# A change to a kernel

A Trainium2 kernel in raw Bass. Each change is traced through the code before it is run; then its result is given, and at the end why.

## The inputs

From the reference program:

~~~python
kernel_name = 'mk_cond_resid_d2_seqx_r4_212a3d'
~~~

The reference program's inputs, by name, type and shape:

~~~text
x: float32 [64, 64, 512]
cond_2048: float32 [64, 512]
L0_cond_W_ih: float32 [512, 1536]
L0_cond_W_hh: float32 [512, 1536]
L0_cond_b_ih: float32 [1536]
L0_cond_b_hh: float32 [1536]
L1_cond_coupling: float32 [512, 512]
L1_cond_bias: float32 [512]
~~~

## The kernel

This version passes the check below. Parts that the changes do not touch are left out, as marked.

~~~python
from contextlib import ExitStack
import concourse.bass as bass
from concourse import mybir
P = 128
F32 = mybir.dt.float32
F16 = mybir.dt.float16
BF16 = mybir.dt.bfloat16
I32 = mybir.dt.int32
ALU = mybir.AluOpType
ACT = mybir.ActivationFunctionType
AX = mybir.AxisListType
RED_MAX = bass.bass_isa.ReduceOp.max
DT = 0.01
EPSILON = 0.08
ALPHA = 0.7
BETA = 0.8
CLAMP = 20.0
HALF = DT / 2
DRIFT = HALF * EPSILON
B_STEP = DRIFT * BETA
STAGE_DT = (HALF, HALF, DT, DT / 6)
OWN = (1.0 + HALF, HALF, DT, 1.0 / 3 + DT / 6)
B_MAX = BETA * CLAMP - ALPHA
B_MIN = -BETA * CLAMP - ALPHA
CHUNK = 4
SLOTS = 4
X_SLOTS = 12
PIECES = 2
MAG_WHH, MAG_COND, MAG_CPL = 0, 1, 2
AHEAD = 9
SIZES_AHEAD = 14
TANH_SCALE = 2.0 ** 15
def gru_rk4_kernel(nc, x_in, cond_in, wih_in, whh_in, cpl_in, bih_in, bhh_in, bias_in, out):
    T, _, _ = x_in.shape
    K = 4
    B = 64
    KB = K * B
    M3 = 12
    assert T % CHUNK == 0 and T >= 4 * CHUNK
# ... lines 40 to 45 stand in the diff
            return ctx.enter_context(nc.sbuf_tensor(name, shape, dt))
        def bank(name):
            return ctx.enter_context(nc.psum_tensor(name, [P, 512], F32))
        def sem(name):
            return ctx.enter_context(nc.semaphore(name))
        wih_hi = sb("wih_hi", [P, K, 1536], F16)
        wih_lo = sb("wih_lo", [P, K, 1536], F16)
        whh_hi = sb("whh_hi", [P, K, 1536], F16)
        whh_lo = sb("whh_lo", [P, K, 1536], F16)
        cpl_hi = sb("cpl_hi", [P, K, 512], F16)
        cpl_lo = sb("cpl_lo", [P, K, 512], F16)
        whh_raw = sb("whh_raw", [P, K * 1536])
        cpl_raw = sb("cpl_raw", [P, K * 512])
        gi = [sb(f"gi{i}", [P, M3, CHUNK, B]) for i in range(2)]
        ring = sb("ring", [P, SLOTS, KB])
        xs_raw = sb("xs_raw", [P, X_SLOTS, KB])
        xs_hi = [sb(f"xs_hi{i}", [P, CHUNK, K, B], F16) for i in range(2)]
        xs_lo = [sb(f"xs_lo{i}", [P, CHUNK, K, B], F16) for i in range(2)]
        xs_scaled = sb("xs_scaled", [P, 2, KB])
        ones = sb("ones", [P, P], BF16)
# ... lines 66 to 68 left out
        gi_unscale = sb("gi_unscale", [P, T // CHUNK])
        wih_sizes = sb("wih_sizes", [P, K], BF16)
        wih_pow2 = sb("wih_pow2", [P, 1])
        wih_scale = sb("wih_scale", [P, 1])
        bih = sb("bih", [P, M3])
        bhh = sb("bhh", [P, M3])
        gi_bias = sb("gi_bias", [P, M3])
# ... lines 76 to 78 left out
        mags = sb("mags", [P, 3])
        allmags = sb("allmags", [P, 3])
        pow2 = sb("pow2", [P, 3])
        scale = sb("scale", [P, 3])
# ... lines 83 to 89 left out
        th_hi = sb("th_hi", [P, KB], F16)
        th_lo = sb("th_lo", [P, KB], F16)
        cube = sb("cube", [P, KB])
# ... lines 93 to 95 left out
        b_state = sb("b_state", [P, KB])
# ... lines 97 to 101 left out
        e1 = sb("e1", [P, KB])
        h = sb("h", [P, KB])
        h_hi = sb("h_hi", [P, KB], F16)
        h_lo = sb("h_lo", [P, KB], F16)
        rz = sb("rz", [P, 2 * KB])
        n_in = sb("n_in", [P, KB])
        n_gate = sb("n_gate", [P, KB])
        h_minus_n = sb("h_minus_n", [P, KB])
# ... lines 110 to 115 stand in the diff
        ps_gi = [bank(f"ps_gi{i}") for i in range(PIECES)]
        ps_act = bank("ps_act")
        ps_own = bank("ps_own")
# ... lines 119 to 129 stand in the diff
        stored = [sem(f"stored{i}") for i in range(SLOTS)]
        wih_hi_ready = sem("wih_hi_ready")
        wih_lo_ready = sem("wih_lo_ready")
        mags_ready = sem("mags_ready")
        allmags_ready = sem("allmags_ready")
        consts_ready = sem("consts_ready")
        max_steps = sem("max_steps")
        whh_scaling = sem("whh_scaling")
        cpl_scaling = sem("cpl_scaling")
        whh_hi_ready = sem("whh_hi_ready")
        whh_lo_ready = sem("whh_lo_ready")
        cpl_hi_ready = sem("cpl_hi_ready")
        cpl_lo_ready = sem("cpl_lo_ready")
        gi_bias_ready = sem("gi_bias_ready")
        n_bias_ready = sem("n_bias_ready")
        xs_hi_ready = sem("xs_hi_ready")
        xs_lo_ready = sem("xs_lo_ready")
        xs_scaled_ready = sem("xs_scaled_ready")
        ones_ready = sem("ones_ready")
        x_size_ready = sem("x_size_ready")
        wih_size_ready = sem("wih_size_ready")
        size_summed = sem("size_summed")
        x_scaling = sem("x_scaling")
# ... lines 153 to 159 stand in the diff
        n_summed = sem("n_summed")
        rz_ready = sem("rz_ready")
        n_rh_ready = sem("n_rh_ready")
        n_in_ready = sem("n_in_ready")
# ... lines 164 to 182 left out
        th_hi_ready = sem("th_hi_ready")
        th_lo_ready = sem("th_lo_ready")
        sq_ready = sem("sq_ready")
        cube_ready = sem("cube_ready")
# ... lines 187 to 196 left out
        def wait(eng, s, value):
            if value > 0:
                eng.wait_ge(s, value)
        def rounds(u):
            return 16 * (u // SLOTS + 1)
        def x_slot(u):
            return (u - SLOTS) % X_SLOTS
        def x_rounds(u):
            return 16 * ((u - SLOTS) // X_SLOTS + 1)
        def sums_of(c):
            return c + 1 if c == 0 else c + 2
        def sizes_chunk(t):
            if t == 0:
# ... lines 210 to 221 stand in the diff
            return (t + AHEAD,) if t + AHEAD < T else ()
        def projects(t):
            return 1 <= t and first_piece(t) < LAST_PIECE
        def first_piece(t):
            return FIRST_PIECES + 3 * (t - 1)
# ... lines 227 to 248 stand in the diff
                if before < 2 * CHUNK:
                    sp.wait_ge(xs_lo_ready, before + 1)
                else:
                    sp.wait_ge(xs_scaled_ready, before - 2 * CHUNK + 1)
                sp.dma_start(xs_raw[:, x_slot(u), :], x_in[u, :, :]).then_inc(xs_loaded[x_slot(u)], 16)
            for u in range(SLOTS + X_SLOTS, 2 * CHUNK + X_SLOTS):
                refill_xs(u)
            def step(t):
# ... lines 257 to 259 left out
                if 1 <= t <= T - SLOTS:
                    slot = (t - 1) % SLOTS
                    sp.wait_ge(stored[slot], rounds(t - 1))
                    sp.dma_start(ring[:, slot, :], x_in[t - 1 + SLOTS, :, :]).then_inc(x_loaded[slot], 16)
                sp.wait_ge(out_ready, t + 1)
                sp.dma_start(out[t, :, :], ring[:, t % SLOTS, :]).then_inc(stored[t % SLOTS], 16)
# ... lines 266 to 270 left out
        def _(pe):
            def product(ps, cols, w_hi, w_lo, w_cols, v_hi, v_lo, done, first=0, end=None, before_lo=None):
                count = 3 * cols * K
                for n in range(first, count if end is None else end):
                    part, r = divmod(n, cols * K)
# ... lines 276 to 306 left out
            def sum_over_partitions(sums, sizes, count):
                for i in range(count):
                    mm = nc.tensor.matmul(sums, ones[:, :], sizes[:, i:i + 1], start=False, stop=(i == count - 1),
                                          skip_group_check=True)
                mm.then_inc(size_summed, 1)
            def sum_x_sizes(c, sums):
                pe.wait_ge(x_size_ready, CHUNK * (c + 1))
                sum_over_partitions(sums, x_sizes[:, CHUNK * c:CHUNK * (c + 1)], CHUNK)
            def project(first, lo, hi):
                for n in range(lo, hi):
                    i, r = divmod(n, 3 * K)
                    k, part = divmod(r, 3)
# ... lines 319 to 380 stand in the diff
                more_gates = t + 2 < T
                more_pieces = projects(t)
                first = first_piece(t)
                coupling(t, 0)
# ... lines 385 to 390 stand in the diff
                    project(first, 0, 18)
                coupling(t, 1)
                if t == 0:
                    project(M3 + 2, 0, 4 * 3 * K)
                if more_pieces:
                    project(first, 18, 36)
# ... lines 397 to 406 left out
        def _(act):
            def split_x_hi(u):
                c, half = u // CHUNK, u // CHUNK % 2
                if u < SLOTS:
                    act.wait_ge(x_loaded[u], 16)
                    src = ring[:, u, :]
                else:
                    act.wait_ge(xs_loaded[x_slot(u)], x_rounds(u))
                    src = xs_raw[:, x_slot(u), :]
                act.wait_ge(x_scaling, 4 * c + 3)
                if u >= 2 * CHUNK:
                    act.wait_ge(gi_summed, M3 * (c - 1))
                nc.scalar.activation(xs_hi[half][:, u % CHUNK, :, :].rearrange("p k b -> p (k b)"), src, ACT.Copy,
                                     scale=x_scale[:, c:c + 1]).then_inc(xs_hi_ready, 1)
                if u >= 2 * CHUNK:
                    if u >= 2 * CHUNK + 2:
                        act.wait_ge(xs_lo_ready, u - 1)
                    nc.scalar.activation(xs_scaled[:, u % 2, :], src, ACT.Copy,
                                         scale=x_scale[:, c:c + 1]).then_inc(xs_scaled_ready, 1)
            def store_gi(g):
                act.wait_ge(gi_summed, g + 1)
# ... lines 428 to 443 stand in the diff
                nc.scalar.activation(rz[:, :], ps_rz[:, :], ACT.Tanh, scale=half_unscale[:, 0:1]).then_inc(rz_ready, 1)
            def split_h_hi(u):
                act.wait_ge(h_ready, u + 1)
                nc.scalar.activation(h_hi[:, :], h[:, :], ACT.Copy, scale=scale[:, MAG_COND:MAG_COND + 1]).then_inc(h_hi_ready, 1)
            def gate_n(u):
                act.wait_ge(n_in_ready, u + 1)
                nc.scalar.activation(n_gate[:, :], n_in[:, :], ACT.Tanh).then_inc(n_gate_ready, 1)
            def gate_z(u):
                act.wait_ge(rz_ready, u + 1)
                wait(act, z_part_ready, u)
                nc.scalar.activation(z_gate[:, :], rz[:, KB:2 * KB], ACT.Identity, bias=half[:, 0:1],
                                     scale=0.5).then_inc(z_gate_ready, 1)
            def sum_sizes(dst, src, scratch):
                nc.scalar.activation(scratch, src, ACT.Abs, accum_out=dst).then_inc(sums_ready, 1)
            def seed_e1(u):
                act.wait_ge(e1_raw_ready, u + 1)
                nc.scalar.activation(ps_rk[0][:, 0:KB], e1_raw[:, :], ACT.Copy, scale=rk_scale[:, 0:1]).then_inc(e1_seeded, 1)
            def scale_e1(u):
                act.wait_ge(e1_raw_ready, u + 1)
                nc.scalar.activation(e1[:, :], e1_raw[:, :], ACT.Copy, scale=rk_scale[:, 0:1]).then_inc(e1_ready, 1)
            def keep_b(t):
                wait(act, b_ready, t)
                nc.scalar.activation(b_kept[:, :], b_state[:, :], ACT.Copy, scale=1.0 - B_STEP / 3).then_inc(b_kept_ready, 1)
            def tanh(t, s):
                wait(act, q_ready, 4 * t + s)
                nc.scalar.activation(th, q[:, s, :], ACT.Tanh).then_inc(th_ready, 1)
            def tanh_hi(t, s):
                act.wait_ge(th_ready, 4 * t + s + 1)
                nc.scalar.activation(th_hi[:, :], th, ACT.Copy, scale=TANH_SCALE).then_inc(th_hi_ready, 1)
            def square(t, s):
                nc.scalar.activation(sq, q[:, s, :], ACT.Square,
                                     scale=(STAGE_DT[s] / 3) ** 0.5).then_inc(sq_ready, 1)
            def split_whh_hi(k):
                nc.scalar.activation(whh_hi[:, k, :], whh_raw[:, k * 1536:(k + 1) * 1536], ACT.Copy,
                                     scale=scale[:, MAG_WHH:MAG_WHH + 1]).then_inc(whh_hi_ready, 1)
# ... lines 479 to 484 stand in the diff
            for k in range(K):
                raw = gi[k // 2][:, :, :, :].rearrange("p m j b -> p (m j b)")
                nc.scalar.activation(wih_hi[:, k, :], raw[:, k % 2 * 1536:(k % 2 + 1) * 1536], ACT.Copy,
                                     scale=wih_scale[:, 0:1]).then_inc(wih_hi_ready, 1)
# ... lines 489 to 536 stand in the diff
                more_pieces = projects(t)
                first = first_piece(t)
                if t > 0:
                    tanh(t, 0)
                    tanh_hi(t, 0)
                    square(t, 0)
                if more_cells:
                    gate_rz(t + 1)
                if more_gates:
                    seed_rz(t + 2)
                tanh(t, 1)
                tanh_hi(t, 1)
                square(t, 1)
                if more_cells:
                    gate_n(t + 1)
# ... lines 552 to 557 stand in the diff
                    store_gi(M3 + 2)
                    store_gi(M3 + 3)
                tanh(t, 2)
                tanh_hi(t, 2)
                square(t, 2)
                if more_cells:
                    split_h_hi(t + 1)
# ... lines 565 to 584 left out
        def _(dve):
            def fma(dst, a, c, b, done, op1=ALU.add):
                nc.vector.scalar_tensor_tensor(out=dst, in0=a, scalar=c, in1=b, op0=ALU.mult, op1=op1).then_inc(done, 1)
            def tt(dst, a, b, op, done):
                nc.vector.tensor_tensor(dst, a, b, op).then_inc(done, 1)
            def cell_n_rh(u):
                dve.wait_ge(n_summed, u + 1)
                dve.wait_ge(rz_ready, u + 1)
                nc.vector.scalar_tensor_tensor(out=part, in0=rz[:, 0:KB], scalar=1.0, in1=ps_n[:, 0:KB],
# ... lines 594 to 600 stand in the diff
                dve.wait_ge(h_minus_n_ready, u + 1)
                nc.vector.scalar_tensor_tensor(out=z_part[:, :], in0=rz[:, KB:2 * KB], scalar=1.0, in1=h_minus_n[:, :],
                                               op0=ALU.add, op1=ALU.mult).then_inc(z_part_ready, 1)
            def cell_h(u):
                dve.wait_ge(z_part_ready, u + 1)
                fma(h[:, :], z_part[:, :], 0.5, n_gate[:, :], h_ready)
# ... lines 607 to 612 stand in the diff
                    src = ring[:, u, :]
                else:
                    dve.wait_ge(xs_loaded[x_slot(u)], x_rounds(u))
                    src = xs_raw[:, x_slot(u), :]
                largest(x_sizes[:, u:u + 1], src, x_size_ready)
            def scale_x(c, i):
                power = x_pow2[:, c:c + 1]
                sums = ps_own[:, 0:1] if c == 1 else size_sums[:, c:c + 1]
                if i == 0:
                    dve.wait_ge(size_summed, sums_of(c))
                    nc.vector.tensor_scalar(power, sums, 2.0 ** -60, 2.0 ** -14, op0=ALU.max,
                                            op1=ALU.mult).then_inc(x_scaling, 1)
                elif i == 1:
                    dve.wait_ge(x_scaling, 4 * c + 1)
                    nc.vector.tensor_scalar(power.bitcast(I32), power.bitcast(I32), 0x7F800000, None,
                                            op0=ALU.bitwise_and).then_inc(x_scaling, 1)
                elif i == 2:
                    dve.wait_ge(x_scaling, 4 * c + 2)
                    nc.vector.reciprocal(x_scale[:, c:c + 1], power).then_inc(x_scaling, 1)
                else:
                    dve.wait_ge(wih_scaling, 2)
                    nc.vector.tensor_tensor(gi_unscale[:, c:c + 1], power, wih_pow2[:, :], ALU.mult).then_inc(x_scaling, 1)
            def split_x_lo(u):
                c, half = u // CHUNK, u // CHUNK % 2
                dve.wait_ge(xs_hi_ready, u + 1)
                src = ring[:, u, :] if u < SLOTS else xs_raw[:, x_slot(u), :]
                fma(xs_lo[half][:, u % CHUNK, :, :].rearrange("p k b -> p (k b)"), src, x_scale[:, c:c + 1],
                    xs_hi[half][:, u % CHUNK, :, :].rearrange("p k b -> p (k b)"), xs_lo_ready, ALU.subtract)
            def largest(dst, src, done):
                nc.vector.tensor_reduce(dst, src, AX.X, ALU.max, apply_absolute_value=True).then_inc(done, 1)
            def powers(lo, hi, done):
                nc.vector.tensor_scalar(pow2[:, lo:hi].bitcast(I32), mags[:, lo:hi].bitcast(I32), 0x7F800000, None,
                                        op0=ALU.bitwise_and).then_inc(done, 1)
                dve.wait_ge(done, 3 if hi - lo > 1 else 2)
                nc.vector.tensor_scalar(pow2[:, lo:hi], pow2[:, lo:hi], 2.0 ** -14, None, op0=ALU.mult).then_inc(done, 1)
                dve.wait_ge(done, 4 if hi - lo > 1 else 3)
                nc.vector.reciprocal(scale[:, lo:hi], pow2[:, lo:hi]).then_inc(done, 1)
# ... lines 650 to 670 stand in the diff
            dve.wait_ge(wih_scaling, 1)
            nc.vector.tensor_scalar(wih_pow2[:, :].bitcast(I32), wih_pow2[:, :].bitcast(I32), 0x7F800000, None,
# ... lines 673 to 695 stand in the diff
            nc.vector.tensor_scalar(mags[:, MAG_COND:MAG_COND + 1], allmags[:, MAG_COND:MAG_COND + 1], 1.0, None,
                                    op0=ALU.max).then_inc(whh_scaling, 1)
            dve.wait_ge(whh_scaling, 2)
            powers(MAG_WHH, MAG_COND + 1, whh_scaling)
            dve.wait_ge(whh_scaling, 5)
            nc.vector.tensor_tensor(gh_scale[:, :], scale[:, MAG_WHH:MAG_WHH + 1], scale[:, MAG_COND:MAG_COND + 1],
                                    ALU.mult).then_inc(whh_scaling, 1)
            nc.vector.tensor_tensor(half_unscale[:, :], pow2[:, MAG_WHH:MAG_WHH + 1], pow2[:, MAG_COND:MAG_COND + 1],
# ... lines 704 to 727 stand in the diff
            dve.wait_ge(cpl_scaling, 1)
            powers(MAG_CPL, MAG_CPL + 1, cpl_scaling)
            dve.wait_ge(cpl_scaling, 4)
            nc.vector.tensor_scalar(rk_scale[:, :], scale[:, MAG_CPL:MAG_CPL + 1], TANH_SCALE, None,
                                    op0=ALU.mult).then_inc(cpl_scaling, 1)
            for s in range(4):
                nc.vector.tensor_scalar(rk_unscale[:, s:s + 1], pow2[:, MAG_CPL:MAG_CPL + 1], STAGE_DT[s] / TANH_SCALE, None,
                                        op0=ALU.mult).then_inc(cpl_scaling, 1)
            dve.wait_ge(cpl_scaling, 5)
# ... lines 737 to 756 stand in the diff
                    tt(base[:, :], q[:, 0, :], part, ALU.subtract, base_ready)
                else:
                    dve.wait_ge(q_sum_ready, t + 1)
                    fma(base[:, :], q_sum[:, :], 1.0 / 3, part, base_ready, ALU.subtract)
            def stage_q(t, s):
                dve.wait_ge(rk_summed, 4 * t + s + 1)
                if s == 0:
                    dve.wait_ge(cube_ready, 4 * t + 1)
# ... lines 765 to 807 left out
            def end_q_sum(t):
                dve.wait_ge(q_step_ready, t + 1)
                dve.wait_ge(q_ready, 4 * t + 2)
                fma(q_sum[:, :], q[:, 2, :], 2.0, q_step[:, :], q_sum_ready)
            def end_b(t):
                dve.wait_ge(b_sum_ready, 3 * t + 3)
                dve.wait_ge(q_ready, 4 * t + 3)
                fma(b_raw[:, :], q[:, 3, :], B_STEP / 3, y_b, b_raw_ready)
# ... lines 816 to 845 stand in the diff
                    stage_y(t, 0)
                seed_e(t, 1)
                sum_b(t, 0)
                if t > 0:
                    split_tanh_lo(t, 0)
                    stage_cube(t, 0)
                if more_cells and t > 0:
                    cell_n_rh(t + 1)
                stage_b(t, 0)
                stage_q(t, 0)
# ... lines 856 to 861 stand in the diff
                if t > 0:
                    stage_y(t, 1)
                    seed_e(t, 2)
                split_tanh_lo(t, 1)
                stage_cube(t, 1)
# ... lines 867 to 908 left out
            def split_x_lo(u):
                pool.wait_ge(xs_hi_ready, u + 1)
                pool.wait_ge(xs_scaled_ready, u - 2 * CHUNK + 1)
                half = u // CHUNK % 2
                subtract(xs_lo[half][:, u % CHUNK, :, :].rearrange("p k b -> p (k b)"), xs_scaled[:, u % 2, :],
                         xs_hi[half][:, u % CHUNK, :, :].rearrange("p k b -> p (k b)"), xs_lo_ready)
# ... lines 915 to 964 left out
def kernel(x, cond_2048, L0_cond_W_ih, L0_cond_W_hh, L0_cond_b_ih, L0_cond_b_hh, L1_cond_coupling, L1_cond_bias):
# ... lines 966 to 970 left out
    NB, T, D = x.shape
    K = D // 128
# ... lines 973 to 991 left out
~~~

## The check

Each version is built for the chip and then run in the instruction-level simulator with its race detector on. The run must end, and the outputs must be finite and agree with the reference within bounds. A version can fail by a data race, a semaphore race, a deadlock, NaN or inf, wrong values, a read of memory that it has not written, or a refusal by the build. The simulator fills memory that was never written with NaN and refuses most reads of bytes that still belong to an earlier tile. The race detector takes semaphore waits and drains, with what follows from them, as order. Queue order serves between TensorE's matmuls and transposes, except in the row-tile case below; on another engine it does not order a compute instruction's write after an earlier compute instruction's read, whatever the distance. It also counts as data races, when nothing orders them, two engines on one PSUM bank and 32-partition quadrant, reads included; two matmuls from different row tiles of one tiling mode into one bank and quadrant; and two Pool instructions in which different Q7 cores both read or both write the same 16 partitions, the cores being counted from each operand's start partition. A wait on an engine's compute instruction covers its earlier compute instructions. Most reads of SBUF or PSUM bytes last written under another tensor's name are refused, padding included.

## Change 1, to the kernel above

~~~diff
--- before.py
+++ after.py
@@ -40,6 +40,7 @@
     assert M3 == 3 * CHUNK
     LAST_PIECE = T // CHUNK * M3
     FIRST_PIECES = M3 + 6
+    BY_DVE = 4
     ctx = ExitStack()
     with ctx:
         def sb(name, shape, dt=F32):
@@ -110,6 +111,7 @@
         z_part = sb("z_part", [P, KB])
         z_gate = sb("z_gate", [P, KB])
         half = sb("half", [P, 1])
+        zeros = xs_lo[1][:, 0:2, :, :].rearrange("p j k b -> p (j k b)")
         ps_rk = [bank(f"ps_rk{i}") for i in range(2)]
         ps_rz = bank("ps_rz")
         ps_n = bank("ps_n")
@@ -119,11 +121,15 @@
         th, sq = ps_act[:, 0:KB], ps_act[:, KB:2 * KB]
         y_b, part = ps_own[:, 0:KB], ps_own[:, KB:2 * KB]
         size_sums = ps_rk[1][:, 300:300 + T // CHUNK + 1]
-        start_banks = [ps_n, ps_act] + ps_gi + ps_rk
+        half_rz = [ps_rz[:, 0:KB], ps_rz[:, KB:2 * KB]]
+        start_places = [ps_rk[0][:, 0:KB], ps_rk[1][:, 0:KB], ps_gi[0][:, 0:KB], ps_gi[1][:, 0:KB]] + half_rz + [ps_n[:, 0:KB]]
+        start_places = start_places + start_places[0:4] + start_places[0:1]
+        FIRST_ROUND = 7
         wih_loaded = [sem(f"wih_loaded{k}") for k in range(K)]
         whh_loaded = [sem(f"whh_loaded{k}") for k in range(K)]
         cpl_loaded = sem("cpl_loaded")
         cond_loaded = sem("cond_loaded")
+        h_loaded = sem("h_loaded")
         bias_loaded = sem("bias_loaded")
         x_loaded = [sem(f"x_loaded{i}") for i in range(SLOTS)]
         xs_loaded = [sem(f"xs_loaded{i}") for i in range(X_SLOTS)]
@@ -153,7 +159,8 @@
         wih_scaling = sem("wih_scaling")
         gi_summed = sem("gi_summed")
         gi_ready = sem("gi_ready")
-        rz_marked = sem("rz_marked")
+        gi_first_ready = sem("gi_first_ready")
+        zeros_ready = sem("zeros_ready")
         rz_seeded = sem("rz_seeded")
         n_seeded = sem("n_seeded")
         rz_summed = sem("rz_summed")
@@ -210,12 +217,10 @@
                 return 2
             c, rest = divmod(t + 10, CHUNK)
             return c if rest == 0 and c < T // CHUNK else None
-        def piece_bank(g):
-            if g < M3:
-                return start_banks[g % len(start_banks)], max(0, g - len(start_banks) + 1)
-            if g < M3 + PIECES:
-                return ps_gi[g % PIECES], g - 3
-            return ps_gi[g % PIECES], g - PIECES + 1
+        def piece_place(g):
+            return start_places[g] if g < M3 else ps_gi[g % PIECES][:, 0:KB]
+        def stored_pieces(n):
+            return n - BY_DVE
         def splits_x(t):
             if t < 3:
                 return ((), (8, 9), (10, 11))[t]
@@ -227,22 +232,20 @@
         block = ctx.enter_context(nc.Block())
         @block.sync
         def _(sp):
+            sp.dma_start(q[:, 0, :], cond_in).then_inc(cond_loaded, 16)
             for u in range(SLOTS):
                 sp.dma_start(ring[:, u, :], x_in[u, :, :]).then_inc(x_loaded[u], 16)
             for k in range(K):
                 raw = gi[k // 2][:, :, :, :].rearrange("p m j b -> p (m j b)")
                 sp.dma_start(raw[:, k % 2 * 1536:(k % 2 + 1) * 1536], wih_in[:, k, :]).then_inc(wih_loaded[k], 16)
-            for u in range(SLOTS, 2 * SLOTS):
-                sp.dma_start(xs_raw[:, x_slot(u), :], x_in[u, :, :]).then_inc(xs_loaded[x_slot(u)], 16)
             sp.dma_start(bih[:, :], bih_in).then_inc(bias_loaded, 16)
             sp.dma_start(bhh[:, :], bhh_in).then_inc(bias_loaded, 16)
             sp.dma_start(rk_bias[:, :], bias_in).then_inc(bias_loaded, 16)
-            sp.dma_start(q[:, 0, :], cond_in).then_inc(cond_loaded, 16)
-            sp.dma_start(h[:, :], cond_in).then_inc(cond_loaded, 16)
+            sp.dma_start(h[:, :], cond_in).then_inc(h_loaded, 16)
             for k in range(K):
                 sp.dma_start(whh_raw[:, k * 1536:(k + 1) * 1536], whh_in[:, k * 1536:(k + 1) * 1536]).then_inc(whh_loaded[k], 16)
             sp.dma_start(cpl_raw[:, :], cpl_in).then_inc(cpl_loaded, 16)
-            for u in range(2 * SLOTS, SLOTS + X_SLOTS):
+            for u in range(SLOTS, SLOTS + X_SLOTS):
                 sp.dma_start(xs_raw[:, x_slot(u), :], x_in[u, :, :]).then_inc(xs_loaded[x_slot(u)], 16)
             def refill_xs(u):
                 before = u - X_SLOTS
@@ -319,62 +322,102 @@
                     g = first + i
                     m = g % M3
                     par = g // M3 % 2
-                    ps, stored_first = piece_bank(g)
+                    ps = piece_place(g)
                     if r == 0:
-                        pe.wait_ge(gi_ready, stored_first)
+                        pe.wait_ge(gi_ready, stored_pieces(g - PIECES + 1))
                     if part == 2:
                         w, v = wih_lo, xs_hi[par]
                     else:
                         w, v = wih_hi, (xs_hi, xs_lo)[part][par]
-                    last = nc.tensor.matmul(ps[:, 0:CHUNK * B].rearrange("p (j b) -> p j b", j=CHUNK),
+                    last = nc.tensor.matmul(ps.rearrange("p (j b) -> p j b", j=CHUNK),
                                             w[:, k, m * P:(m + 1) * P], v[:, :, k, :],
                                             start=(r == 0), stop=(r == 3 * K - 1))
                     if r == 3 * K - 1:
                         last.then_inc(gi_summed, 1)
+            def keep_busy(ps, operand, count):
+                for _ in range(count):
+                    nc.tensor.matmul(ps, operand[:, 0:P], operand, start=True, stop=True)
+            pe.wait_ge(zeros_ready, 1)
+            keep_busy(ps_rz[:, :], zeros, 1)
             pe.wait_ge(ones_ready, 3)
             sum_x_sizes(0, size_sums[:, 0:1])
-            pe.wait_ge(wih_size_ready, K)
-            sum_over_partitions(size_sums[:, T // CHUNK:T // CHUNK + 1], wih_sizes[:, :], K)
-            pe.wait_ge(xs_hi_ready, CHUNK)
-            pe.wait_ge(wih_hi_ready, 1)
-            nc.tensor.matmul(ps_rz[:, :], wih_hi[:, 0, 0:P], xs_hi[0][:, 0:2, :, :].rearrange("p j k b -> p (j k b)"),
-                             start=True, stop=True).then_inc(rz_marked, 1)
-            pe.wait_ge(xs_lo_ready, CHUNK)
+            wih_sum = size_sums[:, T // CHUNK:T // CHUNK + 1]
             for k in range(K):
-                for part in range(3):
-                    if part == 0:
-                        pe.wait_ge(wih_hi_ready, k + 1)
-                    if part == 2:
-                        pe.wait_ge(wih_lo_ready, k + 1)
-                    w, v = (wih_lo if part == 2 else wih_hi), (xs_lo[0] if part == 1 else xs_hi[0])
-                    for m, ps in enumerate(start_banks):
-                        last = nc.tensor.matmul(ps[:, 0:CHUNK * B].rearrange("p (j b) -> p j b", j=CHUNK),
+                pe.wait_ge(wih_size_ready, k + 1)
+                mm = nc.tensor.matmul(wih_sum, ones[:, :], wih_sizes[:, k:k + 1], start=False, stop=(k == K - 1),
+                                      skip_group_check=True)
+                if k == K - 1:
+                    mm.then_inc(size_summed, 1)
+                keep_busy(ps_gi[0][:, :], zeros, 6)
+            def first_round(k, part):
+                if part == 0:
+                    pe.wait_ge(wih_hi_ready, k + 1)
+                if part == 2:
+                    pe.wait_ge(wih_lo_ready, k + 1)
+                w, v = (wih_lo if part == 2 else wih_hi), (xs_lo[0] if part == 1 else xs_hi[0])
+                for m in range(FIRST_ROUND):
+                    in_rz = 4 <= m < 6
+                    last = nc.tensor.matmul(start_places[m].rearrange("p (j b) -> p j b", j=CHUNK),
+                                            w[:, k, m * P:(m + 1) * P], v[:, :, k, :],
+                                            start=(k == 0 and part == 0 and not in_rz), stop=(k == K - 1 and part == 2),
+                                            skip_group_check=in_rz)
+                    if k == K - 1 and part == 2:
+                        last.then_inc(gi_summed, 1)
+            def second_round(m):
+                for k in range(K):
+                    for part in range(3):
+                        w, v = (wih_lo if part == 2 else wih_hi), (xs_lo[0] if part == 1 else xs_hi[0])
+                        last = nc.tensor.matmul(start_places[m].rearrange("p (j b) -> p j b", j=CHUNK),
                                                 w[:, k, m * P:(m + 1) * P], v[:, :, k, :],
                                                 start=(k == 0 and part == 0), stop=(k == K - 1 and part == 2))
-                        if k == K - 1 and part == 2:
-                            last.then_inc(gi_summed, 1)
-            project(len(start_banks), 0, (M3 - len(start_banks)) * 3 * K)
+                last.then_inc(gi_summed, 1)
+            def first_gates(k, w, v, last):
+                for m in range(M3):
+                    ps, col = (ps_rz, m) if m < 2 * K else (ps_n, m - 2 * K)
+                    mm = nc.tensor.matmul(ps[:, col * B:(col + 1) * B], w[:, k, m * P:(m + 1) * P],
+                                          v[:, k * B:(k + 1) * B], start=False, stop=last, skip_group_check=True)
+                    if last and m in (2 * K - 1, M3 - 1):
+                        mm.then_inc(rz_summed if m < 2 * K else n_summed, 1)
+            pe.wait_ge(xs_hi_ready, CHUNK)
+            first_round(0, 0)
+            pe.wait_ge(xs_lo_ready, CHUNK)
+            first_round(0, 1)
+            first_round(1, 0)
+            first_round(1, 1)
+            first_round(0, 2)
+            first_round(2, 0)
+            first_round(2, 1)
+            first_round(1, 2)
+            first_round(3, 0)
+            first_round(3, 1)
+            first_round(2, 2)
+            first_round(3, 2)
+            pe.wait_ge(gi_first_ready, 1)
+            second_round(7)
+            pe.wait_ge(gi_first_ready, 2)
+            second_round(8)
+            pe.wait_ge(gi_ready, 1)
+            second_round(9)
+            pe.wait_ge(gi_ready, 2)
+            second_round(10)
             sum_x_sizes(1, ps_own[:, 0:1])
+            pe.wait_ge(gi_ready, 6)
+            second_round(11)
             pe.wait_ge(h_hi_ready, 1)
             pe.wait_ge(h_lo_ready, 1)
             pe.wait_ge(rz_seeded, 1)
             pe.wait_ge(n_seeded, 1)
-            for part, w, v in ((0, whh_hi, h_hi), (1, whh_hi, h_lo), (2, whh_lo, h_hi)):
-                for k in range(K):
-                    if part == 0:
-                        pe.wait_ge(whh_hi_ready, k + 1)
-                    if part == 2:
-                        pe.wait_ge(whh_lo_ready, k + 1)
-                    for m in range(M3):
-                        ps, col = (ps_rz, m) if m < 2 * K else (ps_n, m - 2 * K)
-                        last = nc.tensor.matmul(ps[:, col * B:(col + 1) * B], w[:, k, m * P:(m + 1) * P],
-                                                v[:, k * B:(k + 1) * B], start=False,
-                                                stop=(part == 2 and k == K - 1), skip_group_check=True)
-                        if part == 2 and k == K - 1 and m in (2 * K - 1, M3 - 1):
-                            last.then_inc(rz_summed if m < 2 * K else n_summed, 1)
-            pe.wait_ge(xs_hi_ready, 2 * CHUNK)
-            pe.wait_ge(xs_lo_ready, 2 * CHUNK)
-            project(M3, 0, 2 * 3 * K)
+            for k in range(K):
+                pe.wait_ge(whh_hi_ready, k + 1)
+                first_gates(k, whh_hi, h_hi, False)
+                first_gates(k, whh_hi, h_lo, False)
+                if k > 0:
+                    pe.wait_ge(whh_lo_ready, k)
+                    first_gates(k - 1, whh_lo, h_hi, False)
+            pe.wait_ge(whh_lo_ready, K)
+            first_gates(K - 1, whh_lo, h_hi, True)
+            pe.wait_ge(gi_ready, 7)
+            keep_busy(ps_gi[0][:, :], whh_hi[:, 0, 0:512], 16)
             gates_rz(1, 0, 64)
             pe.wait_ge(cpl_lo_ready, K)
             def step(t):
@@ -385,6 +428,9 @@
                 if t == 0:
                     gates_rz(1, 64)
                     gates_n(1)
+                    pe.wait_ge(xs_hi_ready, 2 * CHUNK)
+                    pe.wait_ge(xs_lo_ready, 2 * CHUNK)
+                    project(M3, 0, 2 * 3 * K)
                 if more_pieces:
                     pe.wait_ge(xs_hi_ready, CHUNK * ((first + 2) // M3 + 1))
                     pe.wait_ge(xs_lo_ready, CHUNK * ((first + 2) // M3 + 1))
@@ -428,16 +474,20 @@
                 m = g % M3
                 act.wait_ge(x_scaling, 4 * (g // M3) + 4)
                 nc.scalar.activation(gi[g // M3 % 2][:, m, :, :].rearrange("p j b -> p (j b)"),
-                                     piece_bank(g)[0][:, 0:CHUNK * B], ACT.Identity,
+                                     piece_place(g), ACT.Identity,
                                      bias=gi_bias[:, m:m + 1], scale=gi_unscale[:, g // M3:g // M3 + 1]).then_inc(gi_ready, 1)
             def seed_rz(u):
-                act.wait_ge(gi_ready, M3 * (u // CHUNK) + 2 * K)
-                act.wait_ge(rz_ready, u) if not (u == 0) else act.wait_ge(rz_marked, 1)
+                if u < CHUNK:
+                    act.wait_ge(gi_ready, 6)
+                    act.wait_ge(gi_first_ready, 2)
+                else:
+                    act.wait_ge(gi_ready, stored_pieces(M3 * (u // CHUNK) + 2 * K))
+                wait(act, rz_ready, u)
                 nc.scalar.activation(ps_rz[:, :].rearrange("p (m b) -> p m b", b=B),
                                      gi[u // CHUNK % 2][:, 0:2 * K, u % CHUNK, :], ACT.Copy,
                                      scale=gh_scale[:, 0:1]).then_inc(rz_seeded, 1)
             def seed_n(u):
-                act.wait_ge(n_rh_ready, u) if u else act.wait_ge(gi_ready, 7)
+                act.wait_ge(n_rh_ready, u) if u else act.wait_ge(gi_ready, 5)
                 nc.scalar.activation(ps_n[:, 0:KB], n_bias[:, :], ACT.Copy).then_inc(n_seeded, 1)
             def gate_rz(u):
                 act.wait_ge(rz_summed, u + 1)
@@ -479,6 +529,10 @@
             def split_cpl_hi(k):
                 nc.scalar.activation(cpl_hi[:, k, :], cpl_raw[:, k * 512:(k + 1) * 512], ACT.Copy,
                                      scale=scale[:, MAG_CPL:MAG_CPL + 1]).then_inc(cpl_hi_ready, 1)
+            act.wait_ge(cond_loaded, 16)
+            tanh(0, 0)
+            tanh_hi(0, 0)
+            square(0, 0)
             for u in range(CHUNK):
                 split_x_hi(u)
             act.wait_ge(wih_scaling, 3)
@@ -489,48 +543,41 @@
             for k in range(2, K):
                 act.wait_ge(whh_loaded[k], 16)
                 sum_sizes(whh_mags[:, k:k + 1], whh_raw[:, k * 1536:(k + 1) * 1536], whh_lo[:, k, :])
+            act.wait_ge(cpl_loaded, 16)
+            sum_sizes(mags[:, MAG_CPL:MAG_CPL + 1], cpl_raw[:, :], cpl_lo[:, :, :].rearrange("p k n -> p (k n)"))
             act.wait_ge(gi_bias_ready, 2)
             act.wait_ge(wih_lo_ready, K)
-            for g in range(8):
-                store_gi(g)
-            act.wait_ge(cond_loaded, 32)
-            act.wait_ge(gi_ready, 8)
-            tanh(0, 0)
-            tanh_hi(0, 0)
-            square(0, 0)
-            store_gi(8)
+            store_gi(2)
+            store_gi(3)
             act.wait_ge(whh_scaling, 8)
             split_whh_hi(0)
             split_whh_hi(1)
+            for g in range(4, 8):
+                store_gi(g)
             seed_rz(0)
             act.wait_ge(n_bias_ready, 1)
             seed_n(0)
             split_whh_hi(2)
             split_whh_hi(3)
+            store_gi(9)
+            store_gi(10)
             for u in range(CHUNK, 2 * CHUNK):
                 split_x_hi(u)
-            store_gi(9)
-            act.wait_ge(cpl_loaded, 16)
-            sum_sizes(mags[:, MAG_CPL:MAG_CPL + 1], cpl_raw[:, :], cpl_lo[:, :, :].rearrange("p k n -> p (k n)"))
-            store_gi(10)
-            store_gi(11)
             act.wait_ge(consts_ready, 2)
             act.wait_ge(half_ready, 1)
-            keep_b(0)
+            gate_rz(0)
+            seed_rz(1)
             act.wait_ge(cpl_scaling, 4)
             split_cpl_hi(0)
+            gate_n(0)
+            seed_n(1)
             split_cpl_hi(1)
-            gate_rz(0)
             split_cpl_hi(2)
-            gate_n(0)
-            store_gi(12)
-            seed_rz(1)
+            split_h_hi(0)
             split_cpl_hi(3)
-            seed_n(1)
-            split_h_hi(0)
+            keep_b(0)
             seed_e1(0)
             scale_e1(0)
-            store_gi(13)
             def step(t):
                 more_cells = t + 1 < T
                 more_gates = t + 2 < T
@@ -552,6 +599,9 @@
                     gate_z(t + 1)
                 if more_pieces:
                     store_gi(first)
+                if t == 0:
+                    store_gi(M3)
+                    store_gi(M3 + 1)
                 if more_gates:
                     seed_n(t + 2)
                 if t == 0:
@@ -594,7 +644,9 @@
                                                op0=ALU.add, op1=ALU.mult).then_inc(n_rh_ready, 1)
             def cell_n_in(u):
                 dve.wait_ge(n_rh_ready, u + 1)
-                dve.wait_ge(gi_ready, M3 * (u // CHUNK + 1))
+                dve.wait_ge(gi_ready, stored_pieces(M3 * (u // CHUNK + 1)))
+                if u == 0:
+                    dve.wait_ge(gi_first_ready, BY_DVE)
                 fma(n_in[:, :].rearrange("p (m b) -> p m b", b=B), part.rearrange("p (m b) -> p m b", b=B),
                     half_unscale[:, 0:1], gi[u // CHUNK % 2][:, 8:12, u % CHUNK, :], n_in_ready)
             def cell_z(u):
@@ -607,6 +659,16 @@
             def split_h_lo(u):
                 dve.wait_ge(h_hi_ready, u + 2)
                 fma(h_lo[:, :], h[:, :], scale[:, MAG_COND:MAG_COND + 1], h_hi[:, :], h_lo_ready, ALU.subtract)
+            def split_tanh_lo(t, s):
+                dve.wait_ge(th_hi_ready, 4 * t + s + 1)
+                dve.wait_ge(sq_ready, 4 * t + s + 1)
+                fma(th_lo[:, :], th, TANH_SCALE, th_hi[:, :], th_lo_ready, ALU.subtract)
+            def stage_cube(t, s):
+                dve.wait_ge(sq_ready, 4 * t + s + 1)
+                if s == 1:
+                    dve.wait_ge(n_in_ready, min(t + 2, T))
+                nc.vector.scalar_tensor_tensor(out=cube[:, :] if s == 0 else part, in0=sq, scalar=-OWN[s], in1=q[:, s, :],
+                                               op0=ALU.add, op1=ALU.mult).then_inc(cube_ready, 1)
             def size_x(u):
                 if u < SLOTS:
                     dve.wait_ge(x_loaded[u], 16)
@@ -650,21 +712,50 @@
             def size_whh(k):
                 dve.wait_ge(whh_loaded[k], 16)
                 largest(whh_mags[:, k:k + 1], whh_raw[:, k * 1536:(k + 1) * 1536], max_steps)
+            nc.vector.memset(zeros, 0.0).then_inc(zeros_ready, 1)
             nc.vector.memset(ones[:, :], 1.0).then_inc(ones_ready, 1)
             nc.vector.memset(size_sums, 0.0).then_inc(ones_ready, 1)
             nc.vector.memset(ps_own[:, 0:1], 0.0).then_inc(ones_ready, 1)
             nc.vector.memset(half[:, :], 0.5).then_inc(half_ready, 1)
+            dve.wait_ge(cond_loaded, 16)
+            largest(mags[:, MAG_COND:MAG_COND + 1], q[:, 0, :], max_steps)
+            nc.vector.tensor_scalar(b_state[:, :], q[:, 0, :], BETA, -ALPHA, op0=ALU.mult, op1=ALU.add).then_inc(consts_ready, 1)
             for u in range(CHUNK):
                 size_x(u)
             for i in range(3):
                 scale_x(0, i)
-            for k in range(K):
+            def size_wih(k):
                 dve.wait_ge(wih_loaded[k], 16)
                 raw = gi[k // 2][:, :, :, :].rearrange("p m j b -> p (m j b)")
                 largest(wih_sizes[:, k:k + 1], raw[:, k % 2 * 1536:(k % 2 + 1) * 1536], wih_size_ready)
-                if k < 2:
-                    split_x_lo(2 * k)
-                    split_x_lo(2 * k + 1)
+            def split_wih_lo(k):
+                dve.wait_ge(wih_hi_ready, k + 1)
+                raw = gi[k // 2][:, :, :, :].rearrange("p m j b -> p (m j b)")
+                fma(wih_lo[:, k, :], raw[:, k % 2 * 1536:(k % 2 + 1) * 1536], wih_scale[:, 0:1], wih_hi[:, k, :],
+                    wih_lo_ready, ALU.subtract)
+            def split_whh_lo(k):
+                dve.wait_ge(whh_hi_ready, k + 1)
+                fma(whh_lo[:, k, :], whh_raw[:, k * 1536:(k + 1) * 1536], scale[:, MAG_WHH:MAG_WHH + 1], whh_hi[:, k, :],
+                    whh_lo_ready, ALU.subtract)
+            def split_cpl_lo(k):
+                dve.wait_ge(cpl_hi_ready, k + 1)
+                fma(cpl_lo[:, k, :], cpl_raw[:, k * 512:(k + 1) * 512], scale[:, MAG_CPL:MAG_CPL + 1], cpl_hi[:, k, :],
+                    cpl_lo_ready, ALU.subtract)
+            def store_first(g):
+                dve.wait_ge(gi_summed, g + 1)
+                dve.wait_ge(gi_bias_ready, 2)
+                dve.wait_ge(wih_lo_ready, K)
+                dve.wait_ge(x_scaling, 4)
+                nc.vector.tensor_scalar(gi[0][:, g, :, :].rearrange("p j b -> p (j b)"), piece_place(g), gi_unscale[:, 0:1],
+                                        gi_bias[:, g:g + 1], op0=ALU.mult, op1=ALU.add).then_inc(gi_first_ready, 1)
+            split_tanh_lo(0, 0)
+            stage_cube(0, 0)
+            size_wih(0)
+            split_x_lo(0)
+            split_x_lo(1)
+            size_wih(1)
+            size_wih(2)
+            size_wih(3)
             dve.wait_ge(size_summed, 2)
             nc.vector.tensor_scalar(wih_pow2[:, :], size_sums[:, T // CHUNK:T // CHUNK + 1], 2.0 ** -60, 2.0 ** -14, op0=ALU.max,
                                     op1=ALU.mult).then_inc(wih_scaling, 1)
@@ -673,23 +764,23 @@
                                     op0=ALU.bitwise_and).then_inc(wih_scaling, 1)
             dve.wait_ge(wih_scaling, 2)
             nc.vector.reciprocal(wih_scale[:, :], wih_pow2[:, :]).then_inc(wih_scaling, 1)
+            split_x_lo(2)
+            split_x_lo(3)
             scale_x(0, 3)
+            size_whh(0)
+            dve.wait_ge(wih_scaling, 3)
+            split_wih_lo(0)
             dve.wait_ge(bias_loaded, 48)
             nc.vector.tensor_tensor(gi_bias[:, 0:8], bih[:, 0:8], bhh[:, 0:8], ALU.add).then_inc(gi_bias_ready, 1)
             nc.vector.tensor_copy(gi_bias[:, 8:12], bih[:, 8:12]).then_inc(gi_bias_ready, 1)
             nc.vector.tensor_scalar(rk_bias[:, :], rk_bias[:, :], -ALPHA / BETA, None, op0=ALU.add).then_inc(consts_ready, 1)
-            dve.wait_ge(cond_loaded, 32)
-            largest(mags[:, MAG_COND:MAG_COND + 1], q[:, 0, :], max_steps)
-            size_whh(0)
-            for k in range(K):
-                dve.wait_ge(wih_hi_ready, k + 1)
-                raw = gi[k // 2][:, :, :, :].rearrange("p m j b -> p (m j b)")
-                fma(wih_lo[:, k, :], raw[:, k % 2 * 1536:(k % 2 + 1) * 1536], wih_scale[:, 0:1], wih_hi[:, k, :],
-                    wih_lo_ready, ALU.subtract)
             size_whh(1)
+            split_wih_lo(1)
+            split_wih_lo(2)
             dve.wait_ge(max_steps, 3)
             dve.wait_ge(sums_ready, 2)
             largest(mags[:, MAG_WHH:MAG_WHH + 1], whh_mags[:, :], mags_ready)
+            split_wih_lo(3)
             dve.wait_ge(allmags_ready, 1)
             nc.vector.tensor_scalar(mags[:, MAG_WHH:MAG_WHH + 1], allmags[:, MAG_WHH:MAG_WHH + 1], 2.0 ** -60, None,
                                     op0=ALU.max).then_inc(whh_scaling, 1)
@@ -704,24 +795,24 @@
                                     ALU.mult).then_inc(whh_scaling, 1)
             dve.wait_ge(whh_scaling, 7)
             nc.vector.tensor_scalar(half_unscale[:, :], half_unscale[:, :], 0.5, None, op0=ALU.mult).then_inc(whh_scaling, 1)
+            store_first(0)
+            store_first(1)
+            dve.wait_ge(h_loaded, 16)
             nc.vector.tensor_scalar(h_hi[:, :], h[:, :], scale[:, MAG_COND:MAG_COND + 1], None, op0=ALU.mult).then_inc(h_hi_ready, 1)
             nc.vector.tensor_scalar(n_bias[:, :].rearrange("p (m b) -> p m b", b=B),
                                     bhh[:, 8:12].unsqueeze(2).broadcast_to([P, K, B]), gh_scale[:, 0:1], None,
                                     op0=ALU.mult).then_inc(n_bias_ready, 1)
             split_h_lo(-1)
-            def split_whh_lo(k):
-                dve.wait_ge(whh_hi_ready, k + 1)
-                fma(whh_lo[:, k, :], whh_raw[:, k * 1536:(k + 1) * 1536], scale[:, MAG_WHH:MAG_WHH + 1], whh_hi[:, k, :],
-                    whh_lo_ready, ALU.subtract)
-            nc.vector.tensor_scalar(b_state[:, :], q[:, 0, :], BETA, -ALPHA, op0=ALU.mult, op1=ALU.add).then_inc(consts_ready, 1)
+            split_whh_lo(0)
             for u in range(CHUNK, 2 * CHUNK):
                 size_x(u)
-            for k in range(K):
-                split_whh_lo(k)
+            split_whh_lo(1)
+            store_first(8)
+            split_whh_lo(2)
             for i in range(4):
                 scale_x(1, i)
-            for u in range(CHUNK, 2 * CHUNK):
-                split_x_lo(u)
+            split_whh_lo(3)
+            store_first(11)
             dve.wait_ge(allmags_ready, 2)
             nc.vector.tensor_scalar(mags[:, MAG_CPL:MAG_CPL + 1], allmags[:, MAG_CPL:MAG_CPL + 1], 2.0 ** -60, None,
                                     op0=ALU.max).then_inc(cpl_scaling, 1)
@@ -737,20 +828,6 @@
             for s in range(3):
                 nc.vector.tensor_scalar(minus_y[:, s:s + 1], rk_scale[:, :], -DRIFT * (1, 1, 2)[s], None,
                                         op0=ALU.mult).then_inc(cpl_scaling, 1)
-            def split_cpl_lo(k):
-                dve.wait_ge(cpl_hi_ready, k + 1)
-                fma(cpl_lo[:, k, :], cpl_raw[:, k * 512:(k + 1) * 512], scale[:, MAG_CPL:MAG_CPL + 1], cpl_hi[:, k, :],
-                    cpl_lo_ready, ALU.subtract)
-            def split_tanh_lo(t, s):
-                dve.wait_ge(th_hi_ready, 4 * t + s + 1)
-                dve.wait_ge(sq_ready, 4 * t + s + 1)
-                fma(th_lo[:, :], th, TANH_SCALE, th_hi[:, :], th_lo_ready, ALU.subtract)
-            def stage_cube(t, s):
-                dve.wait_ge(sq_ready, 4 * t + s + 1)
-                if s == 1:
-                    dve.wait_ge(n_in_ready, min(t + 2, T))
-                nc.vector.scalar_tensor_tensor(out=cube[:, :] if s == 0 else part, in0=sq, scalar=-OWN[s], in1=q[:, s, :],
-                                               op0=ALU.add, op1=ALU.mult).then_inc(cube_ready, 1)
             def stage_base(t, s):
                 dve.wait_ge(cube_ready, 4 * t + s + 1)
                 if s < 3:
@@ -816,30 +893,27 @@
             def clip_b(t):
                 dve.wait_ge(b_raw_ready, t + 1)
                 nc.vector.tensor_scalar(b_state[:, :], b_raw[:, :], B_MIN, B_MAX, op0=ALU.max, op1=ALU.min).then_inc(b_ready, 1)
-            split_tanh_lo(0, 0)
-            stage_cube(0, 0)
             stage_y(0, 0)
-            split_cpl_lo(0)
             cell_n_rh(0)
             cell_n_in(0)
-            split_cpl_lo(1)
+            split_cpl_lo(0)
             dve.wait_ge(n_gate_ready, 1)
             tt(h_minus_n[:, :], h[:, :], n_gate[:, :], ALU.subtract, h_minus_n_ready)
             cell_z(0)
             cell_h(0)
-            split_cpl_lo(2)
-            dve.wait_ge(x_loaded[0], 16)
-            dve.wait_ge(xs_lo_ready, 1)
+            split_cpl_lo(1)
             dve.wait_ge(h_ready, 1)
             tt(ring[:, 0, :], ring[:, 0, :], h[:, :], ALU.add, x1_ready)
             split_h_lo(0)
             dve.wait_ge(x1_ready, 1)
+            dve.wait_ge(consts_ready, 2)
             tt(drive[:, :].rearrange("p (k b) -> p k b", b=B), ring[:, 0, :].rearrange("p (k b) -> p k b", b=B),
                rk_bias[:, :].unsqueeze(2).broadcast_to([P, K, B]), ALU.add, drive_ready)
             start_e(0)
+            split_cpl_lo(2)
             split_cpl_lo(3)
-            for u in range(2 * CHUNK, SIZES_AHEAD):
-                size_x(u)
+            for u in range(CHUNK, 2 * CHUNK):
+                split_x_lo(u)
             def step(t):
                 more_cells = t + 1 < T
                 if t > 0:
@@ -856,6 +930,8 @@
                 if t == 0:
                     stage_y(0, 1)
                     seed_e(0, 2)
+                    for u in range(2 * CHUNK, SIZES_AHEAD):
+                        size_x(u)
                     cell_n_rh(1)
                 if more_cells:
                     cell_n_in(t + 1)
~~~

### Trace

1. Hunks in order.
- `BY_DVE = 4`; `zeros` aliases `xs_lo[1][:, 0:2]` (512 F16 columns).
- `start_places` replaces `start_banks`: g = 0..11 maps to rk0, rk1, gi0, gi1, rz-low, rz-high, ps_n, rk0, rk1, gi0, gi1, rk0.
- New semaphores `h_loaded`, `gi_first_ready`, `zeros_ready`; `rz_marked` removed.
- `piece_place`, `stored_pieces(n) = n - 4`.
- SP: `q` load first, `h` load on `h_loaded`, `xs_raw` loads moved last.
- PE: `keep_busy` on `ps_rz` and `ps_gi[0]`, `first_round`, `second_round`, `first_gates`; `project(M3, ...)` moved into step 0.
- ACT: `seed_rz`/`seed_n` waits changed; `tanh(0, 0)` first; stores 2..7, 9, 10; stores 12, 13 moved into step 0.
- DVE: `store_first` for 0, 1, 8, 11; memset of `zeros`; `b_state`, sizes and splits reordered; `split_x_lo(4..7)` and `size_x(8..13)` moved later.

2. Counts. `gi_summed` rises in g order: 1..7 in `first_round(3, 2)`, 8..12 in the second rounds. `gi_ready` on ACT: g2→1, g3→2, g4→3, g5→4, g6→5, g7→6, g9→7, g10→8, g12→9; from g ≥ 12 the value is g − 3. `gi_first_ready`: g0→1, g1→2, g8→3, g11→4. In `project`, g = 14 waits for `stored_pieces(13) = 9`, the store of g12 from the same bank gi0. g = 12 waits for 7 (g9, gi0), g = 13 for 8 (g10, gi1). `cell_n_in(0)` waits for 8 and 4, which covers m = 8..11. `seed_rz(4)` waits for 16, store of g19, m = 7. These agree.

3. Second-round bank reuse. g7 (rk0) waits `gi_first_ready` 1, g8 (rk1) waits 2, g9 waits `gi_ready` 1, g10 waits 2, g11 (rk0) waits 6, the store of g7. Each overwrite follows the read of its previous content. Does `size_sums` in rk1 collide with piece 1? DVE's last early read is the `wih_pow2` line; `first_round(0, 0)` waits on `wih_hi_ready`, which follows `act.wait_ge(wih_scaling, 3)`. That chain orders it.

4. `ps_rz` accumulation. `keep_busy(ps_rz[:, :], zeros, 1)` has `start=True` over 512 columns, one bank, and writes zero with bits set. Pieces 4 and 5 add with `start=False` onto zero in disjoint columns. `store_gi(4)` waits for `gi_summed` 5 only, while piece 5's last matmul into the same bank increments 6. Is ACT's read of rz-low ordered after that write? Before it ACT runs `act.wait_ge(whh_scaling, 8)`, which DVE reaches before `store_first(0)`; that chain carries `allmags_ready`, `wih_hi_ready` and `size_summed` 2, none of which follows the first round. `store_gi(2)` and `store_gi(3)` wait for 3 and 4. So ACT reads `ps_rz[:, 0:256]` knowing only `gi_summed >= 5`, while the matmul m = 5 of `first_round(3, 2)` writes `ps_rz[:, 256:512]` on all 128 partitions. The Trainium skill, PSUM — Partial Sum Buffer, states that two engines on one bank and quadrant collide even at disjoint columns, and the check counts that pair as a race. Nothing printed orders them: a PSUM bank conflict.

5. Could a wait through DVE close step 4? `act.wait_ge(wih_lo_ready, K)` follows `split_wih_lo(3)`, which waits on ACT only. `gi_bias_ready` 2 is earlier still. `split_whh_hi(0)` and `(1)` carry no wait. The Pool lines behind `allmags_ready` are left out; since `whh_scaling` 8 depends on `mags_ready`, issued before any `store_first`, a path to `gi_summed` 6 does not appear in the printed lines. The finding stands.

6. `seed_rz(0)` waits for `gi_ready` 6 (covers ACT's reads of both halves and `gi_summed` 8) and `gi_first_ready` 2 for m = 0, 1. Its write of `ps_rz` is ordered. `seed_n(0)` waits for 5, the store of g6 out of `ps_n`. Both close.

7. `ps_act`. ACT writes `th`, reads it, writes `sq`; DVE `split_tanh_lo(0, 0)` waits on `th_hi_ready` 1 and `sq_ready` 1, so the engines do not overlap. PE no longer uses this bank at the start.

8. `zeros`. Memset under the tensor `xs_lo1`, read by PE after `zeros_ready` 1. It is overwritten by `split_x_lo(4)`, which waits on `xs_hi_ready` 5; ACT's `split_x_hi(4)` follows `store_gi(10)`, which waited for `gi_summed` 11, later than every `keep_busy` on `zeros`. The last six `keep_busy` matmuls into gi0 precede `first_round` in TensorE order. F16 operands, 128 by 512, are legal.

9. Late `keep_busy(ps_gi[0], whh_hi, 16)` waits for `gi_ready` 7, the read of g9 in gi0. It writes junk that `project(12)` overwrites with `start=True`. The read of `whh_hi[:, 0, 0:512]` follows `whh_hi_ready` 1.

10. `ps_own`. `sum_x_sizes(1, ps_own[:, 0:1])` waits for `x_size_ready` 8; DVE issues `size_x(4..7)` after `split_whh_lo(0)`, needing `whh_hi_ready` 1, which ACT gives before store 4. DVE's `store_first(8)` needs `gi_summed` 9, given before that PE wait. `scale_x(1, 0)` waits for `size_summed` 3; `split_whh_lo(2)` needs ACT past `seed_n(0)`, which needs `n_bias_ready`, issued earlier on DVE. No cycle appears.

11. `seed_e1(0)` writes rk0, last read by DVE `store_first(11)`; it waits on `e1_raw_ready`, presumably from `start_e(0)`, later on DVE; that body is left out. `rk1` against `store_first(8)` likewise rests on left-out lines.

12. Step 0. PE waits for `xs_lo_ready` 8, from DVE before its step 0; ACT stores 12, 13 then 14, 15 in order, and `project(14)` waits for 9 after `coupling(0, 1)`. Store 12 sits after `gate_n(1)`, which needs `gates_n(1)`, issued before `project(12)`. That resolves. `consts_ready` now comes twice from DVE in swapped order; `drive` waits for 2, covering `rk_bias`.

13. Weighing. The counts, the bank reuse and the deadlock checks close on printed waits. The one open fault is `store_gi(4)` reading `ps_rz` after `gi_summed` 5 while the matmul for piece 5 writes the same bank unordered. By the wait structure the pair is unordered on every schedule, and it comes in the prologue before any output. In simulated time the matmul will have finished long before, so the report depends on the detector judging by order, which the check says it does. The forecast is a data race on `ps_rz`.

Verdict before the run: it fails with a data race (chance of passing: 17 in 100).

### Result

The version failed with a data race.

~~~text
PsumBankConflict: PSUM bank conflict (core 0): Activation READ(ps_rz) and the earlier PE WRITE(ps_rz) both use PSUM bank 2, partitions 0-31, and nothing orders them: the earlier instruction is PE instruction #116 and engine Activation is only synchronized with PE instructions through #115.
Prior Instruction I-564 :  PE Matmult out=[dt.float32@ps_rz_set+256:[[512, 128], [1, 256]]] in=[dt.float16@xs_hi0_set+192:[[1024, 128], [256, 4], [1, 64]], dt.float16@wih_lo_set+5248:[[6144, 128], [1, 128]]] start_tensor_calc=False stop_tensor_calc=True tile_size=(128, 128) tile_position=(0, 0)  update:S[gi_summed]++1
Current Instruction I-25824 : ACT Activation wait:S[x_scaling]>=4 out=[dt.float32@gi0_set+1024:[[3072, 128], [1, 256]]] in=[dt.float32@ps_rz_set:[[512, 128], [1, 256]], dt.float32@gi_bias_set+4:[[12, 128], [1, 1]], dt.float32@gi_unscale_set:[[16, 128], [1, 1]], 0] func=ActivationFunctionType.Identity  update:S[gi_ready]++1
~~~

## Trying a fix

Step 4 found it: PE #116 is piece 5's last matmul into `ps_rz_set+256`, while `store_gi(4)` reads `ps_rz_set` synchronized only through #115. The repair must make ACT wait for `gi_summed` 6 before that read; no other printed store shares its bank with a later unfinished piece.

~~~diff
--- before.py
+++ after.py
@@ -553,4 +553,5 @@
             split_whh_hi(0)
             split_whh_hi(1)
+            act.wait_ge(gi_summed, 6)
             for g in range(4, 8):
                 store_gi(g)
~~~

The count 6 is raised by piece 5's last matmul, the final first-round write to `ps_rz`, so both ACT reads follow it. PE's next write there waits for `rz_seeded`. No deadlock arises: `first_round(3, 2)` needs only weight and input splits that ACT and DVE issue before this wait. No count changes. The remaining risk is a second fault hidden behind the first, in the reordered prologue or the left-out bodies using `ps_rk` and `ps_own`. Chance of passing: 83 in 100.

The patched version passed the check.

The run confirms that the added `act.wait_ge(gi_summed, 6)` closes the race and that nothing else in this version fails the check; it was not run on a chip. The patch cures the fault: `store_gi(4)` gives up its overlap with piece 5, and `store_gi(5)` waited for 6 already. The cause says "no other printed store shares its bank with a later unfinished piece", but pieces 0 and 7 share `ps_rk[0]`; `second_round(7)` is held by `gi_first_ready` 1.

## Why change 1 failed

The rule that decides is in the check and in the Trainium skill, PSUM — Partial Sum Buffer: two engines on one bank and quadrant collide even at disjoint columns. Before the change `start_banks` gave twelve pieces turns in six banks, one piece in a bank at a time, so `g + 1` sufficed. On a chip an overlap raises `PSUM_COLLISION` and corrupts reads per that page; the earlier ScalarE work may hide it by timing (not run).

The trace in hindsight. The forecast was right, and step 4 decided it. Step 5 rested on the left-out Pool lines behind `allmags_ready`; the message settles it, since no path through them ordered ScalarE after the piece 5 matmul. Step 11 rested on the left-out bodies of `start_e` and the coupling; the patched version, which adds only a wait before `store_gi(4)`, passed, so the simulator found no race there. The doubt in step 13 is settled too: the detector reported by order. The trace named no second fault, and the patched version showed none.

To carry over. When a change packs two matmul outputs into one PSUM bank, check that each read of either half is ordered against every matmul into that bank on the same quadrants, not only against those into its own columns. Either the reader waits for the matmul, as the patched `store_gi(4)` does, or the matmul waits for the reader, as `second_round(7)` does. A per-piece wait such as `g + 1` that held with one piece per bank needs recounting.
